# A change to a kernel

A Trainium2 kernel in raw Bass. Each change is traced through the code before it is run; then its result is given, and at the end why.

## The inputs

From the reference program:

~~~python
kernel_name = 'mk_seq_postln_d2_jaxref_r8_8f329f'
~~~

The reference program's inputs, by name, type and shape:

~~~text
L0_attn_x: float32 [2, 1024, 256]
L0_attn_w_qkv: float32 [256, 768]
L0_attn_w_out: float32 [256, 256]
L0_attn_ln_scale: float32 [16]
L0_attn_ln_bias: float32 [16]
L0_ffn_gate_w: float32 [2, 256]
L0_ffn_w_gate: float32 [2, 1024, 256]
L0_ffn_w_up: float32 [2, 1024, 256]
L0_ffn_w_down: float32 [2, 256, 1024]
L1_attn_Wq: float32 [256, 256]
L1_attn_bq: float32 [256]
L1_attn_Wk: float32 [256, 256]
L1_attn_bk: float32 [256]
L1_attn_Wv: float32 [256, 256]
L1_attn_bv: float32 [256]
L1_attn_Wo: float32 [256, 256]
L1_attn_bo: float32 [256]
L1_ffn_gate_w: float32 [256, 32]
L1_ffn_wg: float32 [32, 256, 96]
L1_ffn_wu: float32 [32, 256, 96]
L1_ffn_wd: float32 [32, 96, 256]
L1_ffn_sg: float32 [256, 192]
L1_ffn_su: float32 [256, 192]
L1_ffn_sd: float32 [192, 256]
~~~

## The kernel

This version passes the check below. Parts that the changes do not touch are left out, as marked.

~~~python
from contextlib import ExitStack
from itertools import count, zip_longest
import numpy as np
import concourse.bass as bass
from concourse import mybir
F32 = mybir.dt.float32
F32R = mybir.dt.float32r
BF16 = mybir.dt.bfloat16
ALU = mybir.AluOpType
ACT = mybir.ActivationFunctionType
X_AXIS = mybir.AxisListType.X
XY_AXES = mybir.AxisListType.XY
P = 128
BATCH, SEQ, CH = 2, 1024, 256
TILES = SEQ // P
HALF = TILES // 2
ALL_TILES = BATCH * TILES
KB = CH // P
BANK = 512
QCH = 512
# ... lines 21 to 33 left out
    def by(self, *name):
        self.sent += self.step
        assert self.at[name] == self.sent, name
        return self.sem
# ... lines 38 to 40 left out
    def wait_ge(self, signal, *name):
        value = signal.at[name]
        if self.reached.get(signal.sem, 0) < value:
            self.eng.wait_ge(signal.sem, value)
            self.reached[signal.sem] = value
class Ring:
    def __init__(self, n):
        self.free, self.at, self.n = [()] * n, 0, n
    def take(self):
        slot = self.at
        self.at = (self.at + 1) % self.n
        return slot, self.free[slot]
    def give(self, slot, *events):
        self.free[slot] = events
class Attention:
    def __init__(self, layer, heads, softmax, buf):
        self.layer, self.heads, self.softmax = layer, heads, softmax
        self.d = d = CH // heads
        self.rows = 32 if softmax else 64
        self.group = P // self.rows
        self.groups = heads // self.group
# ... lines 62 to 67 stand in the diff
        self.wo_lo = buf("wo_lo", [P, KB, CH], F32R)
        self.cos = buf("cos", [P, TILES, 2, d])
        self.sin = buf("sin", [P, TILES, 2, d])
        self.qk = buf("qk", [P, TILES, 2, CH])
        self.v = buf("v", [P, TILES, self.v_row])
        self.xt = buf("xt", [P, 2 * KB * SEQ], F32R)
        self.xt_hi = self.xt[:, 0:KB * SEQ].rearrange("p (k n) -> p k n", k=KB)
        self.xt_lo = self.xt[:, KB * SEQ:].rearrange("p (k n) -> p k n", k=KB)
        self.q_rows = buf("q_rows", [P, 2, TILES * P], F32R)
        self.k_rows = buf("k_rows", [P, 1, TILES * P], F32R)
# ... lines 78 to 85 stand in the diff
        else:
            self.qk_scale = buf("qk_scale", [P, d])
            self.qk_bias = buf("qk_bias", [P, d])
            self.mom = self.o_cols[:, 1, 0:ROTATING * 8 * heads].rearrange("p (u m g) -> p u m g", u=ROTATING, m=4)
# ... lines 90 to 95 left out
    def pieces(self, rows, slot):
        return rows[:, slot, :].rearrange("p (t h f) -> p t h f", t=TILES, h=self.group)
class Experts:
    def __init__(self, layer, groups, n_experts, buf):
# ... lines 100 to 105 stand in the diff
                      for n in ("gate", "up", "down")}
        self.silu = buf("silu", [P, 2, 512])
        self.hid = buf("hid", [P, 2, 512])
        self.hid_hi = buf("hid_hi", [P, 2, 512], F32R)
        self.hid_lo = buf("hid_lo", [P, 2, 512], F32R)
# ... lines 111 to 114 left out
        self.logits_t = buf("logits_t", [E, T])
        self.tot = buf("tot", [P, ALL_TILES])
        if E == 2:
            self.top = buf("top", [P, ALL_TILES])
# ... lines 119 to 124 stand in the diff
            self.rest = buf("rest", [P, ALL_TILES, E + 8 - TOP_K])
            self.comb = buf("comb", [P, ALL_TILES, E])
            self.comb_rows = buf("comb_rows", [P, ALL_TILES, P], F32R)
# ... lines 128 to 131 left out
    def weights(self, name, n, j, k, slot):
        f0, width, tiles, kind = self.groups[n]
        at = k * width * tiles + j * width
        return tuple(p[:, slot, at:at + width] for p in self.parts[name])
OUT = 6 * BANK
ROUTER_BANKS = (2 * BANK, 5 * BANK)
# ... lines 138 to 157 left out
    rows, slot = (A.q_rows, slot) if which == 0 else (A.k_rows, 0)
# ... lines 159 to 163 left out
def products(pe, dst, lhs, rhs, last=True):
# ... lines 165 to 168 left out
        inst = pe.matmul(dst, a, c, start=i == 0, stop=last and i == len(terms) - 1)
# ... lines 170 to 172 left out
def build_program(nc, ins, out):
    ctx = ExitStack()
    with ctx:
        def sb(name, shape, dt=F32, stack=ctx):
            return stack.enter_context(nc.sbuf_tensor(name, shape, dt))
        def signal(name, engine, step=1):
            return Signal(ctx.enter_context(nc.semaphore(name)), engine, step)
        psum = ctx.enter_context(nc.psum_tensor("psum", [P, 8 * BANK], F32))
        def pair_of_banks(slot, n=1024):
# ... lines 182 to 194 left out
        pick = sb("pick", [2, 2])
# ... lines 196 to 209 left out
        loaded = {}
        def loading(name):
            if name not in loaded:
                loaded[name] = signal(f"loaded_{name}", "DMA", DMA)
            return loaded[name].event()
        weights_loaded = signal("weights_loaded", "DMA", DMA)
        stored = signal("stored", "DMA", DMA)
        turned = signal("turned", "PE")
# ... lines 218 to 221 left out
        hidden = signal("hidden", "PE")
        downed = signal("downed", "PE")
        act_cut = signal("act_cut", "ACT")
        act_copied = signal("act_copied", "ACT")
        act_zeroed = signal("act_zeroed", "ACT")
# ... lines 227 to 236 left out
        added = signal("added", "DVE")
        normed = signal("normed", "DVE")
        routed = signal("routed", "DVE")
        multiplied = signal("multiplied", "DVE")
        pool_set = signal("pool_set", "POOL")
        pool_cut = signal("pool_cut", "POOL")
# ... lines 243 to 245 left out
        def walk(work_of):
            latest = {}
            def do(unit, **what):
                if unit in work_of:
                    work_of[unit](**what)
            def mark(sig, *name):
                latest[sig.engine] = sig.event(*name)
                return latest[sig.engine]
# ... lines 254 to 259 left out
            x_ready = [()] * (ALL_TILES // 4)
# ... lines 261 to 270 left out
            def plan_norm(g):
                ready = x_ready[g]
                names = [("ln", g, next(norm_count), i) for i in range(5)]
                def moments():
                    mark(normed, *names[0])
                    mark(normed, *names[1])
                    mark(normed, *names[2])
                    do("norm_moments", g=g, names=names, ready=ready)
                def root():
                    mark(rooted, *names[2])
                    do("norm_root", g=g, names=names)
                def scale():
                    mark(normed, *names[3])
# ... lines 284 to 290 stand in the diff
                cos_in, sin_in = loading(f"cos{L}"), loading(f"sin{L}")
                mark(act_cut, "w", L)
                w_ready = mark(dve_cut, "w", L)
# ... lines 294 to 304 left out
                if L == 0:
                    for name in ("bias0", "bias1", "pick"):
                        loading(name)
                    for i in range(7):
                        done = mark(pool_set, "bias", i)
# ... lines 310 to 315 stand in the diff
                if A.softmax:
                    pairs.n, pairs.at = 2, 0
                    for slot, free in enumerate((pairs.free[2], pairs.free[2], (*o_free[0], *o_free[1]))):
# ... lines 319 to 324 left out
                def x_to_channels(b, c, free):
                    cols = slice(c * 512, (c + 1) * 512)
                    return plan_to_channels(("x", L, b, c), [x[:, b * TILES + 4 * c + i, :] for i in range(4)],
                                            A.xt_hi[:, :, cols], A.xt_lo[:, :, cols], x_ready[2 * b + c], free)
                for b in range(BATCH):
                    before = before_next if b else start
# ... lines 331 to 486 left out
                    def weights(quad, c, step, maxima=((), ())):
# ... lines 488 to 490 left out
                        for h0 in (0, 2):
# ... lines 492 to 510 left out
                            do("scores", A=A, b=b, quad=quad, c=c, step=step, h0=h0, p_slot=p_slot, p_free=p_free,
                               slot=slot, slot_free=slot_free, q_slot=q_slot, k_slot=k_slot,
                               rows_ready=(*q_ready, *k_ready), qk_done=tuple(qk_done), on_pool=on_pool,
                               before=before, maxima=max_places(*units[0]) if units else None)
# ... lines 515 to 520 left out
                        if keys[0][0] >= 4 * c and poly:
# ... lines 522 to 524 left out
                            ready = [masked]
# ... lines 526 to 528 left out
                    def normalize(quad, t0=0, t1=TILES):
# ... lines 530 to 532 left out
                        pair, pair_free = pairs.take()
                        gone = mark(turned, "o", L, b, quad, t0)
                        if t1 == TILES:
                            oc_ring.give(oc, gone)
                        mark(normalized, L, b, quad, t0, "reciprocal")
# ... lines 538 to 544 stand in the diff
                        cols = slice(c * 512, (c + 1) * 512)
                        out_turned[c] = plan_to_channels(("ao", L, b, c), [A.ao[:, 4 * c + i, :] for i in range(4)],
                                                         A.xt_hi[:, :, cols], A.xt_lo[:, :, cols], (ready,),
# ... lines 548 to 646 left out
            def plan_experts(F, start):
# ... lines 648 to 653 left out
                def weight_parts(n):
# ... lines 655 to 660 left out
                    def cut(i, name, low):
# ... lines 662 to 666 left out
                        do("cut_weights", F=F, n=n, i=i, name=name, low=low, slot=box["slot"],
                           waits=(box["in"], *box["free"], *start))
# ... lines 669 to 673 left out
                for c in range(4):
                    cols = slice(c * 512, (c + 1) * 512)
                    xt_done.append(plan_to_channels(("fx", L, c), [x[:, 4 * c + i, :] for i in range(4)],
                                                    F.xt_hi[:, :, cols], F.xt_lo[:, :, cols], x_ready[c], start))
                banks = Ring(2)
                pairs.n, pairs.at = 3, 0
                all_pairs = tuple(e for free in (*pairs.free, *singles.free) for e in free)
# ... lines 681 to 694 stand in the diff
                        mark(hidden, L, "logits", c)
                        done = mark(act_copied, L, "logits", c)
                        do("logits", F=F, c=c, free=read[c % 2], xt_done=xt_done[c], gw_ready=gw_ready, start=start)
# ... lines 698 to 701 left out
                    do("turn_logits", F=F, waits=(*read[0], *read[1]), start=start)
                    yield
                def routing_two():
                    yield from logits_parts()
                    for i in range(2):
# ... lines 707 to 715 stand in the diff
                    mark(routed, L, "plus one")
                    mark(routed, L, "score")
                    do("route_score", F=F)
# ... lines 719 to 736 left out
                    free = (*banks.free[0], *banks.free[1])
                    for c in range(4):
                        mark(turned, "comb", L, c)
                        done = mark(act_copied, L, "comb", c)
# ... lines 741 to 747 stand in the diff
                    first, last = j == 0, j == tiles - 1
                    done = mark(downed, L, n, c, j)
                    bufs.give(slot, done)
                    scaled = kind[0] == "scaled"
# ... lines 752 to 768 stand in the diff
                        work += weight_parts(n + 1)
                    for c in range(4):
                        for j in range(tiles):
                            slot, free = banks.take()
# ... lines 773 to 784 left out
                            do("expert_tile", F=F, n=n, c=c, j=j, slot=slot, free=free, b_slot=b_slot, b_free=b_free,
                               w_slot=w_state[n, "gate"][0], w_ready=(w_state[n, "gate"][1], w_state[n, "up"][1]),
                               xt_done=xt_done[c], start=start, is_routed=is_routed, comb_done=tuple(comb_done),
                               picks_ready=tuple(picks_ready))
# ... lines 789 to 800 left out
                while pending:
                    down(*pending.pop())
                while work:
                    work.pop(0)()
# ... lines 805 to 819 stand in the diff
                stored.event(c)
        def scored_view(A, c, step, h0, p_slot, slot):
            w = key_steps(c)[step][1]
# ... lines 823 to 827 left out
        def _(sync):
            q = Queue(sync)
            def load(name, dst, src):
                sync.dma_start(dst, src).then_inc(loaded[name].by(), DMA)
# ... lines 832 to 860 left out
            def router_setup(F, start):
                for e in start:
                    q.wait_ge(*e)
                load(f"gw{F.layer}", F.gw[:], ins[f"router{F.layer}"].rearrange("(k p) n -> p k n", p=P))
# ... lines 865 to 871 stand in the diff
                L = F.layer
                for e in free:
# ... lines 874 to 887 left out
            walk(dict(begin=begin, attention_setup=attention_setup, bias_setup=bias_setup, router_setup=router_setup,
                     picks_setup=picks_setup, bring_weights=bring_weights, store=store))
            q.wait_ge(stored, ALL_TILES // 4 - 1)
        @block.tensor
        def _(pe):
            q = Queue(pe)
            scored_max = [None]
            def transposes(dst, tiles):
                for i, tile in enumerate(tiles):
                    inst = pe.transpose(dst[:, i * P:(i + 1) * P], tile, ident[:])
                return inst
# ... lines 899 to 1020 left out
            def project_out(A, b, c, slot, slot_free, turned_out, wo_ready, **_):
# ... lines 1022 to 1026 left out
                for i in range(4):
                    dst = psum[:, base + i * CH:base + (i + 1) * CH]
                    tk = slice((4 * c + i) * P, (4 * c + i + 1) * P)
                    inst = products(pe, dst, [(A.xt_hi[:, k, tk], A.xt_lo[:, k, tk]) for k in range(KB)],
                                    [(A.wo_hi[:, k, :], A.wo_lo[:, k, :]) for k in range(KB)], last=not A.softmax)
                    if A.softmax:
                        inst = pe.matmul(dst, ones[:], bias_rows[:, 3 * CH:4 * CH], start=False, stop=True)
                inst.then_inc(projected.by(A.layer, b, "out", c), 1)
            def logits(F, c, free, xt_done, gw_ready, **_):
                cols = slice(c * 512, (c + 1) * 512)
                base = ROUTER_BANKS[c % 2]
# ... lines 1038 to 1041 left out
                products(pe, psum[0:F.n, base:base + 512], [(F.gw_hi[:, k, :], F.gw_lo[:, k, :]) for k in range(KB)],
                         [(F.xt_hi[:, k, cols], F.xt_lo[:, k, cols]) for k in range(KB)]
                         ).then_inc(hidden.by(F.layer, "logits", c), 1)
            def turn_logits(F, waits, **_):
                E = F.n
                for e in waits:
                    q.wait_ge(*e)
                for t in range(ALL_TILES):
                    base = ROUTER_BANKS[0] + t * E
                    inst = pe.transpose(psum[:, base:base + E], F.logits_t[:, t * P:(t + 1) * P], ident[0:E, 0:E])
# ... lines 1052 to 1062 stand in the diff
                base = slot * 3 * BANK
                halves = [(F.xt_hi[:, k, cols], F.xt_lo[:, k, cols]) for k in range(KB)]
                q.wait_ge(*xt_done)
                for e in free:
                    q.wait_ge(*e)
                for i, name in enumerate(("gate", "up")):
                    q.wait_ge(*w_ready[i])
                    products(pe, psum[0:width, base + i * BANK:base + (i + 1) * BANK],
                             [F.weights(name, n, j, k, w_slot) for k in range(KB)], halves
                             ).then_inc(hidden.by(F.layer, n, c, j, name), 1)
                if is_routed:
                    for e in (*comb_done, *picks_ready):
                        q.wait_ge(*e)
                    pe.matmul(psum[0:width, base + 2 * BANK:base + 3 * BANK],
                              F.pick_f[:, f0 + j * width:f0 + (j + 1) * width], F.comb_t[:, cols], start=True, stop=True
                              ).then_inc(hidden.by(F.layer, n, c, j, "mix"), 1)
            def down(F, n, c, j, slot, w_slot, w_ready, first, last, out_free, **_):
                width = F.groups[n][1]
                w_hi, w_lo = (p[0:width, w_slot, j * CH:(j + 1) * CH] for p in F.parts["down"])
# ... lines 1082 to 1097 stand in the diff
            def copy(dst, src):
                return act.activation(dst, src, ACT.Copy)
            def attention_setup(A, start, **_):
                L = A.layer
                q.wait_ge(loaded[f"wqkv{L}"])
                for e in start:
                    q.wait_ge(*e)
                copy(A.w_hi[:, :, :].rearrange("p k n -> p (k n)"), stage[:, 0:KB * 3 * CH]
                     ).then_inc(act_cut.by("w", L), 1)
            def to_channels(name, hi, free, slot, **_):
                q.wait_ge(turned, *name)
                for e in free:
                    q.wait_ge(*e)
                copy(hi, pair_of_banks(slot).rearrange("p (k n) -> p k n", k=KB)).then_inc(act_cut.by(*name), 1)
            def project(A, b, t, slot, before, **_):
                base = slot * 1024
# ... lines 1114 to 1162 left out
            def weigh(A, b, quad, c, step, closes, oc, oc_free, **_):
# ... lines 1164 to 1168 left out
                bank = A.out_bank(c)
                copy(A.o_cols[:, oc, c * QCH:(c + 1) * QCH], psum[:, bank:bank + QCH]
                     ).then_inc(act_copied.by("o", A.layer, b, quad, c), 1)
            def norm_root(g, names):
                t0, t1 = 4 * g, 4 * g + 4
                q.wait_ge(normed, *names[2])
                act.activation(ln_sd[:, t0:t1], ln_sd[:, t0:t1], ACT.Sqrt).then_inc(rooted.by(*names[2]), 1)
# ... lines 1176 to 1182 stand in the diff
                               ACT.Copy, scale=0.0).then_inc(act_zeroed.by("pick", F.layer), 1)
            def logits(F, c, start, **_):
                base = ROUTER_BANKS[c % 2]
                q.wait_ge(hidden, F.layer, "logits", c)
                for e in start:
                    q.wait_ge(*e)
                copy(F.logits_t[:, c * 512:(c + 1) * 512], psum[0:F.n, base:base + 512]
                     ).then_inc(act_copied.by(F.layer, "logits", c), 1)
            def route_two(F):
                q.wait_ge(routed, F.layer, "before exp", 1)
                act.activation(F.prob[:], F.prob[:], ACT.Exp).then_inc(exped.by(F.layer, "router"), 1)
            def route_score(F):
                q.wait_ge(routed, F.layer, "logits")
                act.activation(F.logits[:], F.logits[:], ACT.Exp, scale=-1.0).then_inc(exped.by(F.layer, "router"), 1)
# ... lines 1197 to 1204 stand in the diff
                q.wait_ge(hidden, F.layer, n, c, j, "gate")
                for e in (*b_free, *start):
                    q.wait_ge(*e)
                act.activation(F.silu[0:width, b_slot, :], psum[0:width, base:base + BANK], ACT.Silu
                               ).then_inc(silued.by(F.layer, n, c, j), 1)
                q.wait_ge(multiplied, F.layer, n, c, j)
                copy(F.hid_hi[0:width, b_slot, :], F.hid[0:width, b_slot, :]).then_inc(act_cut.by(F.layer, n, c, j), 1)
# ... lines 1212 to 1218 stand in the diff
            def begin():
                q.wait_ge(*ident_in)
                dve.tensor_copy(ident_bf[:], ident[:])
                q.wait_ge(*later_in)
                dve.tensor_copy(later_bf[:], later[:]).then_inc(dve_set.by("masks"), 1)
            def attention_setup(A, start, **_):
                L = A.layer
                q.wait_ge(act_cut, "w", L)
# ... lines 1227 to 1233 left out
            def to_channels(name, hi, lo, slot, **_):
                q.wait_ge(act_cut, *name)
                dve.tensor_tensor(lo, pair_of_banks(slot).rearrange("p (k n) -> p k n", k=KB), hi.bitcast(F32),
                                  ALU.subtract).then_inc(dve_cut.by(*name), 1)
# ... lines 1238 to 1357 left out
            def project_out(A, b, c, slot, x_before, **_):
                g = 2 * b + c
                xs = x[:, 4 * g:4 * g + 4, :].rearrange("p t n -> p (t n)")
# ... lines 1361 to 1364 left out
            def norm_moments(g, names, ready):
# ... lines 1366 to 1368 left out
                for t in range(t0, t1):
                    inst = dve.bn_stats(ln_stats[:, t, :], x[:, t, :])
                inst.then_inc(normed.by(*names[0]), 1)
                q.wait_ge(normed, *names[0])
                for t in range(t0, t1):
                    inst = dve.bn_aggr(ln_mean_var[:, t, :], ln_stats[:, t, :])
                inst.then_inc(normed.by(*names[1]), 1)
# ... lines 1376 to 1378 left out
            def norm_scale(g, names):
# ... lines 1380 to 1383 left out
                for t in range(t0, t1):
                    inst = dve.tensor_scalar(x[:, t, :], x[:, t, :], ln_mean_var[:, t, 0:1], ln_rstd[:, t:t + 1],
# ... lines 1386 to 1391 stand in the diff
                dve.memset(F.comb_rows[:].bitcast(F32), 0.0).then_inc(dve_set.by("comb", F.layer), 1)
            def turn_logits(F, start, **_):
                E = F.n
                q.wait_ge(turned, F.layer, "logits")
                for e in start:
                    q.wait_ge(*e)
                dve.tensor_copy(F.logits[:], psum[:, ROUTER_BANKS[0]:ROUTER_BANKS[0] + ALL_TILES * E].rearrange(
                    "p (t n) -> p t n", n=E)).then_inc(routed.by(F.layer, "logits"), 1)
            def route_two(F):
                L, E = F.layer, F.n
                wide = [P, ALL_TILES, E]
                q.wait_ge(routed, L, "logits")
                dve.tensor_tensor(F.top[:], F.logits[:, :, 0], F.logits[:, :, 1], ALU.max
                                  ).then_inc(routed.by(L, "before exp", 0), 1)
                q.wait_ge(routed, L, "before exp", 0)
                dve.tensor_tensor(F.prob[:], F.logits[:], F.top[:].unsqueeze(2).to_broadcast(wide), ALU.subtract
                                  ).then_inc(routed.by(L, "before exp", 1), 1)
                q.wait_ge(exped, L, "router")
                dve.tensor_tensor(F.tot[:], F.prob[:, :, 0], F.prob[:, :, 1], ALU.add
                                  ).then_inc(routed.by(L, "after exp", 0), 1)
                q.wait_ge(routed, L, "after exp", 0)
                dve.reciprocal(F.tot[:], F.tot[:]).then_inc(routed.by(L, "after exp", 1), 1)
                q.wait_ge(routed, L, "after exp", 1)
                dve.tensor_tensor(F.prob[:], F.prob[:], F.tot[:].unsqueeze(2).to_broadcast(wide), ALU.mult
                                  ).then_inc(routed.by(L, "after exp", 2), 1)
                q.wait_ge(routed, L, "after exp", 2)
                dve.tensor_tensor(F.is_top[:, :, 0], F.prob[:, :, 0], F.prob[:, :, 1], ALU.is_ge
                                  ).then_inc(routed.by(L, "after exp", 3), 1)
                dve.tensor_tensor(F.is_top[:, :, 1], F.prob[:, :, 1], F.prob[:, :, 0], ALU.is_gt
                                  ).then_inc(routed.by(L, "after exp", 4), 1)
# ... lines 1422 to 1427 stand in the diff
                dve.tensor_scalar(F.logits[:], F.logits[:], 1.0, None, ALU.add).then_inc(routed.by(L, "plus one"), 1)
                q.wait_ge(routed, L, "plus one")
                q.wait_ge(dve_set, "score", L)
                dve.reciprocal(F.score[:, :, 0:F.n], F.logits[:]).then_inc(routed.by(L, "score"), 1)
            def route_best(F, half):
                q.wait_ge(routed, F.layer, "score")
                for t in range(half * 8, half * 8 + 8):
                    inst = dve.max(F.best[:, t, :], F.score[:, t, 0:F.n])
                inst.then_inc(routed.by(F.layer, "best", half), 1)
            def route_rest(F, half):
# ... lines 1438 to 1442 left out
                for t in range(half * 8, half * 8 + 8):
                    inst = dve.match_replace(F.rest[:, t, :], F.best[:, t, :], F.score[:, t, :], -2.0)
                inst.then_inc(routed.by(L, "rest", half), 1)
            def route_pick(F):
                L, E = F.layer, F.n
                sc = F.score[:, :, 0:E]
                q.wait_ge(routed, L, "rest", 1)
                dve.tensor_tensor(F.comb[:], F.rest[:, :, 0:E], sc, ALU.not_equal).then_inc(routed.by(L, "pick", 0), 1)
                q.wait_ge(routed, L, "pick", 0)
                dve.tensor_tensor(F.comb[:], F.comb[:], sc, ALU.mult).then_inc(routed.by(L, "pick", 1), 1)
                q.wait_ge(routed, L, "pick", 1)
                dve.tensor_reduce(F.tot[:], F.comb[:], X_AXIS, ALU.add).then_inc(routed.by(L, "pick", 2), 1)
            def route_share(F):
                L, E = F.layer, F.n
                wide = [P, ALL_TILES, E]
                q.wait_ge(routed, L, "pick", 2)
                dve.tensor_scalar(F.tot[:], F.tot[:], 1e-20, None, ALU.add).then_inc(routed.by(L, "share", 0), 1)
# ... lines 1460 to 1462 left out
                dve.tensor_tensor(F.comb[:], F.comb[:], F.tot[:].unsqueeze(2).to_broadcast(wide), ALU.mult
                                  ).then_inc(routed.by(L, "share", 2), 1)
                q.wait_ge(routed, L, "share", 2)
                q.wait_ge(dve_set, "comb", L)
                dve.tensor_copy(F.comb_rows[:, :, 0:E], F.comb[:]).then_inc(routed.by(L, "share", 3), 1)
                q.wait_ge(routed, L, "share", 3)
                dve.tensor_tensor(F.comb_rows[:, :, E:2 * E], F.comb[:], F.comb_rows[:, :, 0:E].bitcast(F32),
                                  ALU.subtract).then_inc(routed.by(L, "share", 4), 1)
            def expert_tile(F, n, c, j, slot, b_slot, b_free, is_routed, **_):
                L, width = F.layer, F.groups[n][1]
                base = slot * 3 * BANK
                silu = F.silu[0:width, b_slot, :]
                q.wait_ge(silued, L, n, c, j)
                if is_routed:
                    q.wait_ge(hidden, L, n, c, j, "mix")
# ... lines 1478 to 1480 left out
                q.wait_ge(hidden, L, n, c, j, "up")
                for e in b_free:
# ... lines 1483 to 1512 stand in the diff
            def copy(dst, src):
                return copy_on_pool(pool, dst, src)
            def attention_setup(A, start, **_):
# ... lines 1516 to 1523 left out
                q.wait_ge(loaded[f"wo{L}"])
                copy(hi, src).then_inc(pool_cut.by("wo hi", L), 1)
                q.wait_ge(pool_cut, "wo hi", L)
                pool.tensor_tensor(A.wo_lo[:, :, :].rearrange("p k n -> p (k n)"), src, hi.bitcast(F32), ALU.subtract
                                   ).then_inc(pool_cut.by("wo", L), 1)
            def bias_setup():
                def step(i, inst):
                    inst.then_inc(pool_set.by("bias", i), 1)
# ... lines 1532 to 1618 left out
                rows, cols = (width, tiles * CH) if name == "down" else (P, KB * width * tiles)
# ... lines 1620 to 1629 left out
            def expert_tile(F, n, c, j, b_slot, **_):
                width = F.groups[n][1]
# ... lines 1632 to 1645 left out
def constants(n_experts, expert_width):
# ... lines 1647 to 1655 left out
    i = np.arange(P)
    return {
        "ident": np.eye(P, dtype=f32),
# ... lines 1659 to 1665 stand in the diff
    import concourse.bacc as bacc
    from concourse.bass_utils import run_bass_kernel_spmd
    a = {k: np.asarray(v) for k, v in inputs.items()}
    width = a["L1_ffn_wd"].shape[0] * a["L1_ffn_wd"].shape[1]
# ... lines 1670 to 1689 left out
    feeds, ins = {}, {}
# ... lines 1691 to 1693 left out
        ins[name] = nc.dram_tensor(f"in_{name}", value.shape, mybir.dt.from_np(value.dtype),
                                   kind="ExternalInput").ap()
# ... lines 1696 to 1699 left out
~~~

## The check

Each version is built for the chip and then run in the instruction-level simulator with its race detector on. The run must end, and the outputs must be finite and agree with the reference within bounds. A version can fail by a data race, a semaphore race, a deadlock, NaN or inf, wrong values, a read of memory that it has not written, or a refusal by the build. The simulator fills memory that was never written with NaN and refuses most reads of bytes that still belong to an earlier tile.

## Change 1, to the kernel above

~~~diff
--- before.py
+++ after.py
@@ -62,6 +62,8 @@
         self.quads = heads // 4
         self.groups_per_quad = 4 // self.group
         self.v_row = heads * (d + 1) + 32
+        self.o_cols = buf("o_cols", [P, 2, SEQ])
+        self.ao = buf("ao", [P, TILES, CH])
         self.w_hi = buf("wqkv_hi", [P, KB, 3 * CH], F32R)
         self.w_lo = buf("wqkv_lo", [P, KB, 3 * CH], F32R)
         self.wo_hi = buf("wo_hi", [P, KB, CH], F32R)
@@ -78,8 +80,6 @@
         self.qt = buf("qt", [P, 4, SEQ], F32R)
         self.kt = buf("kt", [P, 4, SEQ], F32R)
         self.probs = buf("probs", [P, WEIGHTS_AHEAD + 3, 4, QCH])
-        self.o_cols = buf("o_cols", [P, 2, SEQ])
-        self.ao = buf("ao", [P, TILES, CH])
         self.o_rcp = buf("o_rcp", [P, 2, TILES, 4])
         if softmax:
             self.neg_max = buf("neg_max", [P, 2, 2, TILES, 4])
@@ -100,6 +100,7 @@
         self.layer, self.groups, self.n = layer, groups, n_experts
         T = BATCH * SEQ
         E = n_experts
+        self.ysum = buf("ysum", [P, KB, T])
         self.xt_hi = buf("fxt_hi", [P, KB, T], F32R)
         self.xt_lo = buf("fxt_lo", [P, KB, T], F32R)
         self.parts = {n: (buf(f"{n}_hi", [P, 2, 1024], F32R), buf(f"{n}_lo", [P, 2, 1024], F32R))
@@ -119,6 +120,12 @@
             self.prob = buf("prob", [P, ALL_TILES, E])
             self.is_top = buf("is_top", [P, ALL_TILES, E])
             self.coef = buf("coef", [P, ALL_TILES, E])
+            self.comb_rows = buf("comb_rows", [P, ALL_TILES, 2 * E], F32R)
+            self.comb_t = buf("comb_t", [2 * E, T], F32R)
+            self.pick_raw = buf("pick_raw", [2 * E, E * P])
+            self.pick_f = buf("pick_f", [2 * E, E * P], F32R)
+            self.coef_all = buf("coef_all", [P, E, T])
+            self.part = buf("part", [P, KB, 512])
         else:
             self.score = buf("score", [P, ALL_TILES, E + 8 - TOP_K])
             self.best = buf("best", [P, ALL_TILES, 8])
@@ -284,7 +291,7 @@
                     x_ready[g] = (mark(normed, *names[4]),)
                     do("norm_scale", g=g, names=names)
                 return [moments, root, scale]
-            def plan_attention(A, start):
+            def plan_attention(A, start, late=()):
                 L, poly = A.layer, not A.softmax
                 HG = A.group
                 w_in, wo_in = loading(f"wqkv{L}"), loading(f"wo{L}")
@@ -310,6 +317,8 @@
                     do("bias_setup")
                     stage_free[0] = (wo_ready, done)
                 q_ring, probs_ring, oc_ring = Ring(2), Ring(WEIGHTS_AHEAD + 3), Ring(2)
+                for slot in range(2):
+                    oc_ring.give(slot, *late)
                 kt_ring = Ring(4)
                 qt_ring = (Ring(2), Ring(2)) if A.softmax else (Ring(4),)
                 k_turned = [(), ()]
@@ -538,7 +547,7 @@
                         done = mark(normalized, L, b, quad, t0)
                         pairs.give(pair, done)
                         do("normalize", A=A, b=b, quad=quad, t0=t0, t1=t1, oc=oc, o_ready=tuple(o_ready), pair=pair,
-                           pair_free=pair_free, before=before)
+                           pair_free=pair_free, before=(*before, *late))
                         return done
                     out_turned = {}
                     def turn_out(c, ready):
@@ -681,14 +690,14 @@
                 for slot in range(2):
                     banks.give(slot, *all_pairs)
                 out_free = [tuple(e for free in o_free for e in free) + all_pairs]
-                comb_done, coef_ready, picks_ready = [], [], []
+                comb_done, coef_ready, picks_ready, sum_ready = [], {}, [], {}
+                loading(f"pick_f{L}")
                 if E != 2:
                     mark(dve_set, "score", L)
                     mark(dve_set, "comb", L)
-                    loading("pick_f")
                     mark(act_zeroed, "pick set", L)
-                    picks_ready.append(mark(act_zeroed, "pick", L))
-                    do("picks_setup", F=F, start=start)
+                picks_ready.append(mark(act_zeroed, "pick", L))
+                do("picks_setup", F=F, start=start)
                 def logits_parts():
                     read = [all_pairs, all_pairs]
                     for c in range(4):
@@ -707,9 +716,24 @@
                         mark(routed, L, "before exp", i)
                     mark(exped, L, "router")
                     for i in range(6):
-                        done = mark(routed, L, "after exp", i)
-                    coef_ready.append(done)
+                        mark(routed, L, "after exp", i)
+                    for i in range(2):
+                        mark(routed, L, "share", i)
                     do("route_two", F=F)
+                    yield
+                    read = [(), ()]
+                    for c in range(4):
+                        mark(turned, "comb", L, c)
+                        read[c % 2] = (mark(act_copied, L, "comb", c),)
+                        do("turn_comb", F=F, c=c, waits=read[c % 2] if c > 1 else ())
+                        comb_done.append(read[c % 2][0])
+                    for e in range(E):
+                        for c in range(4):
+                            mark(hidden, L, "coef", e, c)
+                            done = mark(act_copied, L, "coef", e, c)
+                            do("spread_coef", F=F, e=e, c=c, waits=(comb_done[c], *read[c % 2], *picks_ready))
+                            read[c % 2] = (done,)
+                            coef_ready[e, c] = done
                 def routing_many():
                     yield from logits_parts()
                     mark(exped, L, "router")
@@ -741,7 +765,7 @@
                         do("turn_comb", F=F, c=c, waits=(comb_done[c - 2],) if c > 1 else free)
                         comb_done.append(done)
                 bufs = Ring(2)
-                pending, work, laid_anew = [], [], []
+                pending, work, laid_anew, late = [], [], [], []
                 def down(n, c, j, slot, bank_slot):
                     f0, width, tiles, kind = groups[n]
                     w_slot, w_ready = w_state[n, "down"]
@@ -752,17 +776,26 @@
                     if last:
                         if c == 3:
                             w_ring.give(w_slot, done)
-                        for i in range(4 if scaled else 1):
-                            total = mark(added, L, "experts", n, c, i)
+                        left = sum_ready[c] = mark(added, L, "left", n, c)
+                        if scaled and n:
+                            sum_ready[c] = mark(added, L, "sum", n, c)
                     do("down", F=F, n=n, c=c, j=j, slot=slot, w_slot=w_slot, w_ready=w_ready, first=first, last=last,
-                       out_free=out_free[0] if first else (), coef_ready=tuple(coef_ready), x_before=x_ready[c],
-                       scaled=scaled, kind=kind)
+                       out_free=out_free[0] if first else (), coef=kind[1] if scaled else None,
+                       coef_ready=coef_ready[kind[1], c] if scaled and last else None)
                     if last:
-                        out_free[0] = (total,)
-                        x_ready[c] = (total,)
+                        out_free[0] = (left,)
                         if n == len(groups) - 1:
                             laid_anew[:] = fence()
-                            work.extend(plan_norm(c))
+                            work.extend([lambda: None, lambda: back(c)])
+                def back(c):
+                    slot, free = banks.take()
+                    gone = mark(turned, L, "back", c)
+                    done = mark(added, L, "back", c)
+                    banks.give(slot, done)
+                    do("back", F=F, c=c, slot=slot, free=free, ready=sum_ready[c], x_before=x_ready[c])
+                    x_ready[c] = (done,)
+                    late[:] = [gone]
+                    work.extend(plan_norm(c))
                 for n, (f0, width, tiles, kind) in enumerate(groups):
                     routing = (routing_two() if E == 2 else routing_many()) if n == 0 else None
                     if n + 1 < len(groups):
@@ -805,15 +838,15 @@
                 for slot in range(3):
                     pairs.give(slot, latest["PE"], latest["DVE"])
                 o_free[:] = [(latest["PE"], latest["DVE"])] * 2
-                return tuple(laid_anew)
+                return tuple(laid_anew), tuple(late)
             x_ready[0] = (loading("x0"),)
             mark(dve_set, "masks")
             for c in range(1, ALL_TILES // 4):
                 x_ready[c] = (loading(f"x{c}"),)
             do("begin")
             free = plan_attention(attention0, ())
-            free = plan_experts(experts0, free)
-            free = plan_attention(attention1, free)
+            free, late = plan_experts(experts0, free)
+            free = plan_attention(attention1, free, late)
             plan_experts(experts1, free)
             for c in range(ALL_TILES // 4):
                 do("store", c=c, ready=x_ready[c])
@@ -865,7 +898,7 @@
             def picks_setup(F, start):
                 for e in start:
                     q.wait_ge(*e)
-                load("pick_f", F.pick_raw[:], ins["pick_f"])
+                load(f"pick_f{F.layer}", F.pick_raw[:], ins[f"pick_f{F.layer}"])
             def bring_weights(F, n, free):
                 f0, width, tiles, _ = F.groups[n]
                 cols = width * tiles
@@ -1052,11 +1085,25 @@
                 inst.then_inc(turned.by(F.layer, "logits"), 1)
             def turn_comb(F, c, waits):
                 bank = (2 + 3 * (c % 2)) * BANK
-                q.wait_ge(routed, F.layer, "share", 4)
+                q.wait_ge(routed, F.layer, "share", 1 if F.n == 2 else 4)
                 for e in waits:
                     q.wait_ge(*e)
-                transposes(psum[:, bank:bank + 512], [F.comb_rows[:, 4 * c + i, :].bitcast(F32) for i in range(4)]
+                transposes(psum[0:F.comb_t.shape[0], bank:bank + 512],
+                           [F.comb_rows[:, 4 * c + i, :].bitcast(F32) for i in range(4)]
                            ).then_inc(turned.by("comb", F.layer, c), 1)
+            def spread_coef(F, e, c, waits):
+                bank = ROUTER_BANKS[c % 2]
+                for w in waits:
+                    q.wait_ge(*w)
+                pe.matmul(psum[:, bank:bank + 512], F.pick_f[:, e * P:(e + 1) * P], F.comb_t[:, c * 512:(c + 1) * 512],
+                          start=True, stop=True).then_inc(hidden.by(F.layer, "coef", e, c), 1)
+            def back(F, c, slot, free, ready, **_):
+                base = slot * 3 * BANK
+                for e in free:
+                    q.wait_ge(*e)
+                q.wait_ge(*ready)
+                tiles = [F.ysum[:, k, t * P:(t + 1) * P] for t in range(4 * c, 4 * c + 4) for k in range(KB)]
+                transposes(psum[:, base:base + 1024], tiles).then_inc(turned.by(F.layer, "back", c), 1)
             def expert_tile(F, n, c, j, slot, free, w_slot, w_ready, xt_done, is_routed, comb_done, picks_ready, **_):
                 f0, width, tiles, kind = F.groups[n]
                 cols = slice(c * 512, (c + 1) * 512)
@@ -1082,16 +1129,17 @@
                 q.wait_ge(*w_ready)
                 for e in out_free:
                     q.wait_ge(*e)
-                for a, w in ((F.hid_hi, w_hi), (F.hid_hi, w_lo), (F.hid_lo, w_hi)):
-                    q.wait_ge(*((act_cut if a is F.hid_hi else pool_cut), F.layer, n, c, j))
-                    for i in range(4):
-                        inst = pe.matmul(psum[:, OUT + i * CH:OUT + (i + 1) * CH], a[0:width, slot, i * P:(i + 1) * P], w,
-                                         start=first and a is F.hid_hi and w is w_hi and i % 2 == 0,
-                                         stop=last and a is F.hid_lo, skip_group_check=True)
+                for h, w in ((F.hid_hi, w_hi), (F.hid_hi, w_lo), (F.hid_lo, w_hi)):
+                    q.wait_ge(*((act_cut if h is F.hid_hi else pool_cut), F.layer, n, c, j))
+                    for k in range(KB):
+                        inst = pe.matmul(psum[:, OUT + k * BANK:OUT + (k + 1) * BANK], w[:, k * P:(k + 1) * P],
+                                         h[0:width, slot, :], start=first and h is F.hid_hi and w is w_hi,
+                                         stop=last and h is F.hid_lo, skip_group_check=True)
                 inst.then_inc(downed.by(F.layer, n, c, j), 1)
             walk(dict(to_channels=to_channels, project=project, turn=turn, max_unit=max_unit, turn_max=turn_max,
                      scores=scores, weigh=weigh, normalize=normalize, project_out=project_out, logits=logits,
-                     turn_logits=turn_logits, turn_comb=turn_comb, expert_tile=expert_tile, down=down))
+                     turn_logits=turn_logits, turn_comb=turn_comb, spread_coef=spread_coef, expert_tile=expert_tile,
+                     down=down, back=back))
         @block.scalar
         def _(act):
             q = Queue(act)
@@ -1176,7 +1224,10 @@
             def picks_setup(F, start):
                 for e in start:
                     q.wait_ge(*e)
-                q.wait_ge(loaded["pick_f"])
+                q.wait_ge(loaded[f"pick_f{F.layer}"])
+                if F.n == 2:
+                    copy(F.pick_f[:], F.pick_raw[:]).then_inc(act_zeroed.by("pick", F.layer), 1)
+                    return
                 copy(F.pick_f[0:2 * F.n, :], F.pick_raw[:]).then_inc(act_zeroed.by("pick set", F.layer), 1)
                 q.wait_ge(*ident_in)
                 act.activation(F.pick_f[2 * F.n:P, :], ident[0:P - 2 * F.n, 0:1].to_broadcast([P - 2 * F.n, F.F]),
@@ -1197,8 +1248,13 @@
             def turn_comb(F, c, **_):
                 bank = (2 + 3 * (c % 2)) * BANK
                 q.wait_ge(turned, "comb", F.layer, c)
-                copy(F.comb_t[:, c * 512:(c + 1) * 512], psum[:, bank:bank + 512]
+                copy(F.comb_t[:, c * 512:(c + 1) * 512], psum[0:F.comb_t.shape[0], bank:bank + 512]
                      ).then_inc(act_copied.by(F.layer, "comb", c), 1)
+            def spread_coef(F, e, c, **_):
+                bank = ROUTER_BANKS[c % 2]
+                q.wait_ge(hidden, F.layer, "coef", e, c)
+                copy(F.coef_all[:, e, c * 512:(c + 1) * 512], psum[:, bank:bank + 512]
+                     ).then_inc(act_copied.by(F.layer, "coef", e, c), 1)
             def expert_tile(F, n, c, j, slot, b_slot, b_free, start, **_):
                 width = F.groups[n][1]
                 base = slot * 3 * BANK
@@ -1212,7 +1268,7 @@
             walk(dict(attention_setup=attention_setup, to_channels=to_channels, project=project, head_centre=head_centre,
                      head_root=head_root, cut=cut, turn=turn, turn_max=turn_max, scores=scores,
                      weigh=weigh, norm_root=norm_root, picks_setup=picks_setup, logits=logits, route_two=route_two,
-                     route_score=route_score, turn_comb=turn_comb, expert_tile=expert_tile))
+                     route_score=route_score, turn_comb=turn_comb, spread_coef=spread_coef, expert_tile=expert_tile))
         @block.vector
         def _(dve):
             q = Queue(dve)
@@ -1386,6 +1442,8 @@
                                              ALU.subtract, ALU.mult)
                 inst.then_inc(normed.by(*names[4]), 1)
             def picks_setup(F, start):
+                if F.n == 2:
+                    return
                 for e in start:
                     q.wait_ge(*e)
                 dve.memset(F.score[:], -1.0).then_inc(dve_set.by("score", F.layer), 1)
@@ -1422,6 +1480,11 @@
                 q.wait_ge(routed, L, "after exp", 4)
                 dve.tensor_tensor(F.coef[:], F.prob[:], F.is_top[:], ALU.mult
                                   ).then_inc(routed.by(L, "after exp", 5), 1)
+                q.wait_ge(routed, L, "after exp", 5)
+                dve.tensor_copy(F.comb_rows[:, :, 0:E], F.coef[:]).then_inc(routed.by(L, "share", 0), 1)
+                q.wait_ge(routed, L, "share", 0)
+                dve.tensor_tensor(F.comb_rows[:, :, E:2 * E], F.coef[:], F.comb_rows[:, :, 0:E].bitcast(F32),
+                                  ALU.subtract).then_inc(routed.by(L, "share", 1), 1)
             def route_score(F):
                 L = F.layer
                 q.wait_ge(exped, L, "router")
@@ -1483,30 +1546,39 @@
                     q.wait_ge(*e)
                 dve.tensor_tensor(F.hid[0:width, b_slot, :], psum[0:width, base + BANK:base + 2 * BANK], silu, ALU.mult
                                   ).then_inc(multiplied.by(L, n, c, j), 1)
-            def down(F, n, c, j, last, scaled, kind, coef_ready, x_before, **_):
+            def down(F, n, c, j, last, coef, coef_ready, **_):
                 if not last:
                     return
                 L = F.layer
+                cols = slice(c * 512, (c + 1) * 512)
+                y = psum[:, OUT:OUT + KB * BANK].rearrange("p (k n) -> p k n", k=KB)
+                total = F.ysum[:, :, cols]
                 q.wait_ge(downed, L, n, c, j)
-                for e in (*coef_ready, *x_before):
-                    q.wait_ge(*e)
-                if scaled:
-                    for i in range(4):
-                        t = 4 * c + i
-                        dve.scalar_tensor_tensor(
-                            x[:, t, :], psum[:, OUT + i * CH:OUT + (i + 1) * CH], F.coef[:, t, kind[1]:kind[1] + 1],
-                            x[:, t, :], ALU.mult, ALU.add).then_inc(added.by(L, "experts", n, c, i), 1)
-                else:
-                    xs = x[:, 4 * c:4 * c + 4, :].rearrange("p t n -> p (t n)")
-                    dve.tensor_tensor(xs, psum[:, OUT:OUT + 1024], xs, ALU.add
-                                      ).then_inc(added.by(L, "experts", n, c, 0), 1)
+                if coef is None:
+                    inst = dve.tensor_tensor(total, y, total, ALU.add) if n else dve.tensor_copy(total, y)
+                    inst.then_inc(added.by(L, "left", n, c), 1)
+                    return
+                q.wait_ge(*coef_ready)
+                dve.tensor_tensor(F.part[:] if n else total, y,
+                                  F.coef_all[:, coef, cols].unsqueeze(1).to_broadcast([P, KB, 512]), ALU.mult
+                                  ).then_inc(added.by(L, "left", n, c), 1)
+                if n:
+                    q.wait_ge(added, L, "left", n, c)
+                    dve.tensor_tensor(total, F.part[:], total, ALU.add).then_inc(added.by(L, "sum", n, c), 1)
+            def back(F, c, slot, x_before, **_):
+                base = slot * 3 * BANK
+                xs = x[:, 4 * c:4 * c + 4, :].rearrange("p t n -> p (t n)")
+                q.wait_ge(turned, F.layer, "back", c)
+                for e in x_before:
+                    q.wait_ge(*e)
+                dve.tensor_tensor(xs, psum[:, base:base + 1024], xs, ALU.add).then_inc(added.by(F.layer, "back", c), 1)
             walk(dict(begin=begin, attention_setup=attention_setup, to_channels=to_channels, project=project,
                      rope_sum=rope_sum, head_mean=head_mean, head_centre=head_centre, head_spread=head_spread,
                      head_root=head_root, head_scale=head_scale, cut=cut, max_unit=max_unit, cut_max=cut_max,
                      scores=scores, normalize=normalize, project_out=project_out, norm_moments=norm_moments,
                      norm_scale=norm_scale, picks_setup=picks_setup, turn_logits=turn_logits, route_two=route_two,
                      route_score=route_score, route_best=route_best, route_rest=route_rest, route_pick=route_pick,
-                     route_share=route_share, expert_tile=expert_tile, down=down))
+                     route_share=route_share, expert_tile=expert_tile, down=down, back=back))
         @block.gpsimd
         def _(pool):
             q = Queue(pool)
@@ -1659,7 +1731,8 @@
         "later": np.stack([np.where(i[None, :] > i[:, None], f32(MASKED), f32(0)),
                            np.where(i[None, :] < i[:, None], f32(MASKED), f32(0))], 1),
         "pick": np.eye(2, dtype=f32),
-        "pick_f": np.tile(np.repeat(np.eye(n_experts, dtype=f32), expert_width, axis=1), (2, 1)),
+        "pick_f0": np.tile(np.repeat(np.eye(2, dtype=f32), P, axis=1), (2, 1)),
+        "pick_f1": np.tile(np.repeat(np.eye(n_experts, dtype=f32), expert_width, axis=1), (2, 1)),
         "cos0": cos0, "sin0": sin0, "cos1": cos1, "sin1": sin1,
     }
 def kernel(**inputs):
~~~

### Trace

1. The hunks, in order.
- Attention: `o_cols` and `ao` move ahead of the weights.
- Experts: `ysum [P, KB, T]` becomes the first buffer. For E == 2 there are also `comb_rows`, `comb_t`, `pick_raw`, `pick_f`, `coef_all` and `part`.
- `plan_attention` gains `late`, which goes into `oc_ring` and into `before` of `normalize`.
- `plan_experts`: `coef_ready` and `sum_ready` become dicts, and `pick_f{L}` is loaded for both layers.
- `routing_two` gains the events "share" 0 and 1, four `turn_comb` steps and eight `spread_coef` steps through ROUTER_BANKS (banks 2 and 5).
- Plan of `down`: events "left" and "sum" replace "experts". `back(c)` takes a slot from `banks`.
- The return value becomes a pair. The load is renamed per layer.
- PE: `turn_comb` is narrowed, `spread_coef` and `back` are new, and `down` swaps its operands and writes banks 6 and 7.
- ACT: `picks_setup`, `turn_comb`, `spread_coef`.
- DVE: an early return in `picks_setup`, two "share" instructions, a new `down`, and `back`.
- Constants: `pick_f0`, `pick_f1`.

2. Overlay of attention and expert buffers. `ysum` takes 2*2048*4 = 16384 bytes per partition. `o_cols` takes 2*1024*4 = 8192 and `ao` takes 8*256*4 = 8192, together 16384. If both sets start at one base, `ysum` covers exactly these two. Could `o_cols` or `ao` be written in attention 1 while `back` still reads `ysum`? The plan drains with `while work: work.pop(0)()` before it returns, so every PE `back` precedes attention 1's projections on the PE queue. The Trainium skill's TensorE page says matmuls start and complete in program order. Writes of `o_cols` and `ao` derived from those projections therefore come after the reads. The write line of `ao` is left out; nothing printed contradicts this order.

3. Space. The additions for E == 2 come to: `comb_rows` 16*4*4 = 256, `comb_t` 2048*4 = 8192, `pick_raw` and `pick_f` 1024 each, `coef_all` 2*2048*4 = 16384, `part` 4096, `ysum` 16384. That is 47360 bytes on the expert side. The shared buffers and the allocation base are left out, so the total cannot be formed. The printed expert buffers (fxt 32768, parts 49152, the silu and hid buffers 16384, `logits_t` 8192) plus these make about 154 KB, which alone does not exceed the SBUF.

4. `picks_setup`, layer 0. SP loads `pick_f0`, shape [4, 256]: `np.repeat(np.eye(2), P, axis=1)` is [2, 256], tiled twice. `pick_raw` is [2*E, E*P] = [4, 256], which matches. ACT waits `loaded["pick_f0"]`, copies, and increments `act_zeroed.by("pick", 0)`. The plan marks "pick set" only for E != 2, so counts and names agree. DVE returns early at E == 2, and its `dve_set` marks stay under `if E != 2`. That agrees too.

5. `route_two` on DVE. The plan marks "after exp" 0 to 5 and then "share" 0 and 1, and the engine emits that same order. `comb_rows[:, :, 0:2]` gets the rounded coefficient and `[2:4]` the remainder, with a wait on "share" 0 between them. All four columns are written before the transposes, which wait `"share", 1 if F.n == 2 else 4`.

6. `turn_comb` in `routing_two`, run by hand. The plan lines are:
`mark(turned, "comb", L, c)`
`read[c % 2] = (mark(act_copied, L, "comb", c),)`
`do("turn_comb", F=F, c=c, waits=read[c % 2] if c > 1 else ())`
- c = 0: `read[0]` becomes the event (act_copied, 0, "comb", 0), and waits is (). PE waits for "share" 1, transposes four [128, 4] tiles into `psum[0:4, bank 2]` and increments turned. ACT waits for turned, then copies.
- c = 1: the same on bank 5, waits ().
- c = 2: `read[0]` is first overwritten with the event of "comb" 2. After that, `waits=read[0]` is evaluated. Which event does PE receive: the copy of c = 0, which freed the bank, or that of c = 2?

7. Following that question. Python evaluates the `do` arguments after the assignment, so waits is ((act_copied, 0, "comb", 2),). `routing_many` orders this differently: it passes `(comb_done[c - 2],) if c > 1` and appends only afterwards, so there the older event is used. On PE, `turn_comb` runs `for e in waits: q.wait_ge(*e)` before `transposes(...).then_inc(turned.by("comb", F.layer, c), 1)`. On ACT, `turn_comb` runs `q.wait_ge(turned, "comb", F.layer, c)` before the copy that carries `act_copied.by(F.layer, "comb", c)`. So PE at c = 2 waits for an increment that ACT makes only after PE's transpose at c = 2.

8. Can the wait be skipped or met otherwise? `Queue.wait_ge` emits the instruction when `self.reached.get(signal.sem, 0) < value`. The value is `signal.at[name]` for "comb" 2. `by` asserts `self.at[name] == self.sent` as increments are emitted, so that number is exactly the count after ACT's copy for c = 2. Every earlier act_copied increment gives a smaller number, and later ones sit behind this copy on the ACT queue. PE cannot have reached the value earlier, because no previous wait names it. Neither queue can go round its own wait: each reads its waits in order. The cycle is closed on every schedule.

9. Is the path taken? `free, late = plan_experts(experts0, free)` reaches `routing_two()` if E == 2. The constants build `pick_f0` with `np.eye(2)` for layer 0, so experts0 has two experts. The lines that advance the generator are left out, but `coef_ready[kind[1], c]` is filled only after these four trips, so the scaled groups need them. If some `down` read the dict too early, the build would stop with a missing key. That depends on unseen lines and is not assumed.

10. `spread_coef`. Here `waits=(comb_done[c], *read[c % 2], *picks_ready)` is evaluated before `read[c % 2] = (done,)`, so this loop uses the previous event of the bank. At c = 0 it holds "comb" 2, and at e = 1, c = 0 it holds e = 0, c = 2. This order is right; only the comb loop is reversed.

11. `down`. PE writes `w[:, k*128:(k+1)*128]` against `h[0:width, slot, :]` into bank 6+k, with 512 columns each, one group per bank and `start` on the first product. DVE reads both banks and then increments "left". For n > 0 and scaled, "sum" follows with its wait. For n = 0 it writes `total` directly. The marks match the emissions.

12. `back`. Eight transposes in order t, then k fill 1024 columns from `slot*3*BANK`, which is token-major like `x[:, 4c:4c+4, :]`. PE waits on the slot's `free` and on `ready`. DVE waits for turned and for `x_before`. The order is sound.

13. Weighing. The arithmetic and names found elsewhere hold, and the space total stays open. The certain fault is in the third trip of the comb loop of layer 0: PE waits for ACT's copy of the very transpose that it has yet to issue. The forecast is a deadlock between the PE and ACT queues, before any coefficient is spread.

Verdict before the run: it deadlocks (chance of passing: 3 in 100).

### Result

The version deadlocked.

~~~text
DeadlockException: Deadlock detected!
simulate(): machine quiescent with 62 timeline(s) still parked — deadlock:
  core 0 I-11991: parked on SemWait { wait: SyncWait { sync_type: semaphore, id: 102, ant_name: Some("turned"), wait_mode: sem_ge_imm, wait_value: Some(66), wait_reg: None }, receive_overhead_ns: 8 }
  core 0 I-14721: parked on SemWait { wait: SyncWait { sync_type: semaphore, id: 115, ant_name: Some("silued"), wait_mode: sem_ge_imm, wait_value: Some(5), wait_reg: None }, receive_overhead_ns: 11 }
  core 0 I-17849: parked on SemWait { wait: SyncWait { sync_type: semaphore, id: 109, ant_name: Some("act_cut"), wait_mode: sem_ge_imm, wait_value: Some(66), wait_reg: None }, receive_overhead_ns: 35 }
[cut]
~~~

## Trying a fix

Steps 6 to 8 found it. The message parks I-11991 on `turned` at 66, likely ACT's wait for the third comb transpose; `silued` at 5 and `act_cut` at 66 are likely waits downstream of it. PE's `act_copied` wait is not in the lines before the cut.

~~~diff
--- before.py
+++ after.py
@@ -725,7 +725,8 @@
                     for c in range(4):
                         mark(turned, "comb", L, c)
-                        read[c % 2] = (mark(act_copied, L, "comb", c),)
-                        do("turn_comb", F=F, c=c, waits=read[c % 2] if c > 1 else ())
-                        comb_done.append(read[c % 2][0])
+                        done = mark(act_copied, L, "comb", c)
+                        do("turn_comb", F=F, c=c, waits=read[c % 2])
+                        read[c % 2] = (done,)
+                        comb_done.append(done)
                     for e in range(E):
                         for c in range(4):
~~~

Trips 2 and 3 now wait for the copies of trips 0 and 1, which ACT can finish first; trips 0 and 1 still get empty tuples. `spread_coef` still finds the copies of trips 2 and 3 in `read`. No count or buffer changes. What the deadlock hid remains a risk: the overlay of `ysum` with `o_cols` and `ao`, the swapped `down` and the late `back` have not run to the end. The printed orders support them, so a pass is more likely than not. Chance of passing: 80 in 100.

The patched version passed the check.

The pass confirms that the comb loop's order was the fault and that nothing behind the deadlock fails this check; the patched version was not run on a chip. The patch cures it: trips 2 and 3 keep the wait that frees their bank, and no part of the change is given up. Tying 66 to the third comb transpose rests on left-out lines. The `late` waits and the overlay passed with the whole and were not tested alone.

## Why change 1 failed

The rule comes from the code: a wait may not name an increment that depends on the waiting instruction's own result. Before the change `routing_two` had no comb loop, and `routing_many` passes `comb_done[c - 2]` and appends afterwards. A chip would hang too, since both waits are real semaphore waits (not run). The Trainium skill's page on debugging hangs names unsatisfiable semaphore waits as a usual cause.

The trace in hindsight. The forecast was right, and by the real cause. Steps 6 to 8 decided it, and they hold. Recounting gives 47360 bytes of additions, and 153856 for these together with the expert buffers that step 3 lists, which is its "about 154 KB". Step 2 rested on left-out lines for the writes of `ao`, step 3 left the space total open, and step 9 left open how the generator is advanced. The result settles that the build accepts the program, its buffers included, and that execution reaches the deadlock. The pass of the patched version, with the same buffers and the same `down` and `back`, settles the overlay doubt for the simulator only.

To carry over. Where a planning loop keeps the last event per bank in a variable, check whether the wait list is read before or after the new event is stored, by running the first trip that reuses a bank.
